# Two residual graph attention layers with layer norm and adjacency masks

A Trainium2 kernel in raw Bass, and a series of changes to it. Each change is traced through the code, then its result is given.

The sync queue streams the adjacency matrix through the four slots of `stage`, and the vector and GPSIMD engines turn the chunks into a byte `mask` that stays in SBUF for both layers. A first loop of `UNITS + 2` iterations pipelines layer 0: the scalar engine makes normalised rows and the tanh, the tensor engine transposes and multiplies, and the vector engine copies `pT` to `hT_sb` and builds `fg`. Each value block is stored in `gmat` as an fp16 high part by `make_hi` and a remainder by `make_lo`, while the power of two of each softmax weight scales mask blocks into the eight-slot `ring`. The tensor engine sums the products of `ring` and `gmat` in PSUM, and the vector engine collects each group of 512 rows, normalises it and prepares layer 1. Counting semaphores order everything between engines, and `link`, `mark` and `settle` order dependent instructions on one engine.

## The reference

~~~python
import numpy as np
import jax
import jax.numpy as jnp
def _softmax(x, axis=-1):
    return jax.nn.softmax(x, axis=axis)
def _gelu(x):
    return jax.nn.gelu(x, approximate=True)
def _silu(x):
    return jax.nn.silu(x)
def _sigmoid(x):
    return jax.nn.sigmoid(x)
def _layernorm(x, axis=-1, eps=1e-05):
    m = jnp.mean(x, axis=axis, keepdims=True)
    v = jnp.var(x, axis=axis, keepdims=True)
    return (x - m) / jnp.sqrt(v + eps)
def _scatter_add(tgt, idx, src, axis=0):
    return tgt.at[idx].add(src)
def _segment_sum(src, seg, n):
    return jax.ops.segment_sum(src, seg, n)
kernel_name = 'mk_adj_preln_d2_adj_r2_49934f'
def setup_inputs(seed: int=0):
    np.random.seed(seed)
    _w = jnp.asarray
    def _rec_inputs():
        import jax
        import jax.numpy as jnp
        _gk = jax.random.key(seed)
        x = -0.0006008 + 1.001 * jax.random.normal(jax.random.fold_in(_gk, 1), (4096, 128), jnp.float32)
        _a = jax.random.bernoulli(jax.random.fold_in(_gk, 2), 0.000488281, (4096, 4096))
        adj = _a.astype(jnp.int32)
        return (x, adj)
    x, adj = _rec_inputs()
    def _L0_gnn_setup():
        import jax, jax.numpy as jnp
        import numpy as np
        N, D_IN, D_OUT = (5000, 128, 128)
        key = jax.random.key(seed)
        k1, k2, k3, k4 = jax.random.split(key, 4)
        def xavier(k, shape, gain=1.414):
            fan_in, fan_out = (shape[0], shape[1])
            bound = gain * np.sqrt(6.0 / (fan_in + fan_out))
            return jax.random.uniform(k, shape, jnp.float32, -bound, bound)
        return {'input': jax.random.normal(k1, (N, D_IN), jnp.float32), 'adj': jax.random.randint(k2, (N, N), 0, 2, jnp.int32), 'M': N, 'W': xavier(k3, (D_IN, D_OUT)), 'b': jnp.zeros((D_OUT,), jnp.float32), 'a': xavier(k4, (D_OUT, 1))}
    _L0_gnn_all = _L0_gnn_setup()
    _L0_gnn_in = {k: v for k, v in _L0_gnn_all.items() if k in ('W', 'b', 'a')}
    del _L0_gnn_all
    def _L1_gnn_setup():
        import jax, jax.numpy as jnp
        import numpy as np
        KEEP_RATIO = 0.5
        TEMP = 1.0
        NEG_BIG = -9000000000000000.0
        N_NODE = 4096
        FEA_DIM = 128
        HID_DIM = 128
        key = jax.random.key(seed)
        ks = jax.random.split(key, 7)
        features = jax.random.normal(ks[0], (N_NODE, FEA_DIM), dtype=jnp.float32)
        adj = jax.random.randint(ks[1], (N_NODE, N_NODE), 0, 2, dtype=jnp.int32)
        W1 = jax.random.normal(ks[2], (HID_DIM, FEA_DIM), dtype=jnp.float32) * 0.001
        b1 = jax.random.normal(ks[3], (HID_DIM,), dtype=jnp.float32) * 0.001
        W2 = jax.random.normal(ks[4], (HID_DIM, FEA_DIM), dtype=jnp.float32) * 0.001
        Ww = jax.random.normal(ks[5], (1, HID_DIM), dtype=jnp.float32) * 0.001
        bw = jax.random.normal(ks[6], (1,), dtype=jnp.float32) * 0.001
        return {'features': features, 'adj': adj, 'W1': W1, 'b1': b1, 'W2': W2, 'Ww': Ww, 'bw': bw}
    _L1_gnn_all = _L1_gnn_setup()
    _L1_gnn_in = {k: v for k, v in _L1_gnn_all.items() if k in ('W1', 'b1', 'W2', 'Ww', 'bw')}
    del _L1_gnn_all
    return {'x': x, 'adj': adj, 'L0_gnn_W': _L0_gnn_in['W'], 'L0_gnn_b': _L0_gnn_in['b'], 'L0_gnn_a': _L0_gnn_in['a'], 'L1_gnn_W1': _L1_gnn_in['W1'], 'L1_gnn_b1': _L1_gnn_in['b1'], 'L1_gnn_W2': _L1_gnn_in['W2'], 'L1_gnn_Ww': _L1_gnn_in['Ww'], 'L1_gnn_bw': _L1_gnn_in['bw']}
def reference(x, adj, L0_gnn_W, L0_gnn_b, L0_gnn_a, L1_gnn_W1, L1_gnn_b1, L1_gnn_W2, L1_gnn_Ww, L1_gnn_bw):
    import jax
    import jax.numpy as jnp
    def _L0_gnn_ref(input, adj, M, W, b, a):
        import jax, jax.numpy as jnp
        import numpy as np
        N, D_IN, D_OUT = (5000, 128, 128)
        h = jnp.tanh(input @ W + b)
        inp = input @ W
        e = (h @ a)[:, 0]
        valid = jnp.sum(h, axis=1) != 0
        mask = (adj[:M] > 0) & valid[None, :]
        neg = jnp.asarray(-1e+30, h.dtype)
        scores = jnp.where(mask, e[None, :], neg)
        m = jnp.max(scores, axis=1, keepdims=True)
        w = jnp.where(mask, jnp.exp(scores - m), 0.0)
        denom = jnp.sum(w, axis=1, keepdims=True)
        att = w / jnp.maximum(denom, 1e-30)
        return att @ inp
    def _L1_gnn_ref(features, adj, W1, b1, W2, Ww, bw):
        import jax, jax.numpy as jnp
        import numpy as np
        KEEP_RATIO = 0.5
        TEMP = 1.0
        NEG_BIG = -9000000000000000.0
        N_NODE = 4096
        FEA_DIM = 128
        HID_DIM = 128
        s1 = features @ W1.T + b1
        s2 = features @ W2.T
        w = Ww[0]
        u = s1 @ w + bw[0]
        v = s2 @ w
        raw_att = u[:, None] + v[None, :]
        att = jnp.where(adj > 0, raw_att, NEG_BIG) * TEMP
        att = jax.nn.softmax(att, axis=1)
        prop_fea = att @ features
        adj_num = jnp.sum(adj, axis=1)
        adj_mask = (adj_num > 0).astype(features.dtype)[:, None]
        prop_fea = adj_mask * prop_fea + (1.0 - adj_mask) * features
        out = (1.0 - KEEP_RATIO) * prop_fea + KEEP_RATIO * features
        return out
    h = jnp.maximum(_layernorm(x, axis=-1), 0.0)
    x = x + _L0_gnn_ref(h, adj, 4096, L0_gnn_W, L0_gnn_b, L0_gnn_a)
    h = jnp.maximum(_layernorm(x, axis=-1), 0.0)
    x = x + _L1_gnn_ref(h, adj, L1_gnn_W1, L1_gnn_b1, L1_gnn_W2, L1_gnn_Ww, L1_gnn_bw)
    return x
_drawn_inputs = setup_inputs
def setup_inputs(seed=0):
    import zlib
    import numpy as np
    out = dict(_drawn_inputs(seed))
    spreads = {'L0_gnn_b': (0.0, 0.651)}
    factors = {'L1_gnn_W2': 175.775, 'L1_gnn_Ww': 182.468, 'L1_gnn_W1': 64.0, 'L1_gnn_b1': 64.0}
    for name, (base, spread) in spreads.items():
        noise = np.random.default_rng([zlib.crc32(name.encode()), seed]).standard_normal(out[name].shape)
        drawn = base * np.exp(spread * noise) if base else spread * noise
        out[name] = jnp.asarray(drawn.astype(out[name].dtype))
    for name, factor in factors.items():
        out[name] = (out[name] * factor).astype(out[name].dtype)
    return out
~~~

## The kernel

This version passes the check below.

~~~python
from contextlib import ExitStack
import concourse.bass as bass
from concourse import mybir
P = 128
N = 4096
D = 128
JB = N // P
GI = 512
GT = GI // P
NG = N // GI
CJ = 2
NCHUNK = NG * JB // CJ
CPG = JB // CJ
UNITS = JB // GT
STAGE = 4
RING = 8
E1 = D + 1
LN_EPS = 1e-5
NORM_MAX = float(D) ** 0.5
SPAN = 64.0
G_SCALE = (64.0, 1024.0)
TINY = 1e-37
F32 = mybir.dt.float32
F16 = mybir.dt.float16
BF16 = mybir.dt.bfloat16
I32 = mybir.dt.int32
U8 = mybir.dt.uint8
ALU = mybir.AluOpType
ACT = mybir.ActivationFunctionType
AX_X = mybir.AxisListType.X
RMAX = bass.bass_isa.ReduceOp.max
RADD = bass.bass_isa.ReduceOp.add
EXP_BITS = 0x7F800000
MANT_BITS = 0x007FFFFF
ONE_BITS = 0x3F800000
DVE_SLOTS = ((0, 3, 6), (0, 1, 3, 4, 6))
DVE_PER_GROUP = tuple(len(s) * JB // RING for s in DVE_SLOTS)
ACT_PER_GROUP = tuple(JB - n for n in DVE_PER_GROUP)
def scaled_count(layer, jb, of_dve):
    return sum(1 for j in range(jb + 1) if (j % RING in DVE_SLOTS[layer]) == of_dve)
def masks_due(unit):
    return min(NG * UNITS, unit + 1 + max(0, 8 - unit // 4))
def gat2_kernel(nc, x, adj_chunks, w0, b0, a0, w1, b1, w2, ww, bw, out):
    x_tiles = x.rearrange("(t p) d -> p t d", p=P)
    out_tiles = out.rearrange("(t p) d -> p t d", p=P)
    with ExitStack() as ctx:
        def sb(name, shape, dt):
            return ctx.enter_context(nc.sbuf_tensor(name, shape, dt))
        def sem(name):
            return ctx.enter_context(nc.semaphore(name))
        mask = sb("mask", [P, NG, JB * GI], U8)
        rows = sb("rows", [P, JB, D], F32)
        gmat = [sb(f"gmat{n}", [P, JB, 2 * E1], F16) for n in range(2)]
        stage = sb("stage", [P, STAGE, CJ * GI], I32)
        ring = sb("ring", [P, RING, GI], BF16)
        h_sb = sb("h_sb", [P, 2, GT, D], F32)
        hT_sb = sb("hT_sb", [P, GI], F32)
        thT_sb = sb("thT_sb", [P, GI], F32)
        fg = sb("fg", [P, GT, E1], F32)
        sums = sb("sums", [P, 2, GT, E1], F32)
        uprod = sb("uprod", [P, GT, D], F32)
        early = gmat[1][:].rearrange("p j e -> p (j e)").bitcast(F32)
        ident, w0_sb, w0n, ones, wwb = (early[:, n * P:(n + 1) * P] for n in range(5))
        w2w1b1 = early[:, 5 * P:5 * P + 2 * D + 1]
        a1 = sb("a1", [P, 2], F32)
        b0col = sb("b0col", [P, 1], F32)
        wwcol = sb("wwcol", [P, 1], F32)
        bwcol = sb("bwcol", [P, 1], F32)
        uv = sb("uv", [P, 2 * D + 1], F32)
        absw = sb("absw", [P, 2], F32)
        allw = sb("allw", [P, 2], F32)
        wexp = sb("wexp", [P, 2], F32)
        nrm = sb("nrm", [P, 4], F32)
        negc = sb("negc", [P, 1], F32)
        stats = sb("stats", [P, JB, 6], F32)
        meanvar = sb("meanvar", [P, JB, 2], F32)
        veps = sb("veps", [P, JB], F32)
        minus_half = sb("minus_half", [P, JB], F32)
        rstd = sb("rstd", [P, JB], F32)
        nbias = sb("nbias", [P, JB], F32)
        wgt = [sb(f"wgt{n}", [P, JB], F32) for n in range(2)]
        pow2 = [sb(f"pow2{n}", [P, JB], F32) for n in range(2)]
        frac = sb("frac", [P, JB], F32)
        gfrac = sb("gfrac", [P, JB], F32)
        rden = sb("rden", [P, 2, GT], F32)
        vdot = sb("vdot", [P, JB], F32)
        udot = sb("udot", [P, 4, JB], F32)
        rho = sb("rho", [P, JB], F32)
        hcoef = sb("hcoef", [P, GT], F32)
        acc = ctx.enter_context(nc.psum_tensor("acc", [P, 8, GI], F32))
        pT, pZ, pI, pE = (acc[:, 4 + n, :] for n in range(4))
        w_landed = sem("w_landed")
        x_landed = [sem(f"x_landed{n}") for n in range(4)]
        adj_landed = [sem(f"adj_landed{n}") for n in range(STAGE)]
        masked_dve = sem("masked_dve")
        masked_pool = sem("masked_pool")
        scaled_dve = sem("scaled_dve")
        scaled_act = sem("scaled_act")
        blocks_done = sem("blocks_done")
        acc_free = sem("acc_free")
        consts_ready = sem("consts_ready")
        absw_ready = sem("absw_ready")
        allw_ready = sem("allw_ready")
        wwb_ready = sem("wwb_ready")
        uv_summed = sem("uv_summed")
        uv_ready = sem("uv_ready")
        nrm_ready = sem("nrm_ready")
        nrm_root = sem("nrm_root")
        negc_ready = sem("negc_ready")
        w0n_ready = sem("w0n_ready")
        var_ready = sem("var_ready")
        rstd_ready = sem("rstd_ready")
        nbias_ready = sem("nbias_ready")
        h_ready = sem("h_ready")
        turned = sem("turned")
        hT_ready = sem("hT_ready")
        zi_done = sem("zi_done")
        th_ready = sem("th_ready")
        e_done = sem("e_done")
        wgt_ready = sem("wgt_ready")
        pow2_ready = sem("pow2_ready")
        fg_ready = sem("fg_ready")
        hi_ready = sem("hi_ready")
        lo_ready = sem("lo_ready")
        h2_ready = sem("h2_ready")
        vdot_ready = sem("vdot_ready")
        u_ready = sem("u_ready")
        rho_ready = sem("rho_ready")
        out_ready = sem("out_ready")
        out_landed = [sem(f"out_landed{n}") for n in range(2)]
        dve_step = sem("dve_step")
        pool_step = sem("pool_step")
        block = ctx.enter_context(nc.Block())
        @block.sync
        def _(sp):
            for q in range(4):
                sp.dma_start(rows[:, 8 * q:8 * q + 8, :], x_tiles[:, 8 * q:8 * q + 8, :]).then_inc(x_landed[q], 16)
            for s in range(STAGE):
                sp.dma_start(stage[:, s, :], adj_chunks[s]).then_inc(adj_landed[s], 16)
            with sp.Fori(1, NCHUNK // STAGE) as turn:
                for s in range(STAGE):
                    sp.wait_ge(masked_pool if s % 2 else masked_dve, (turn - 1) * 2 + s // 2 + 1)
                    sp.dma_start(stage[:, s, :], adj_chunks[bass.ds(turn * STAGE + s, 1), :, :].rearrange(
                        "o p c -> p (o c)")).then_inc(adj_landed[s], 16)
            for g in range(NG):
                sp.wait_ge(out_ready, GT * (g + 1))
                sp.dma_start(out_tiles[:, GT * g:GT * g + GT, :], sums[:, g % 2, :, 0:D]).then_inc(out_landed[g % 2], 16)
            for n in range(2):
                sp.wait_ge(out_landed[n], 16 * NG // 2)
        def make_mask(eng, c, done):
            eng.wait_ge(adj_landed[c % STAGE], 16 * (c // STAGE + 1))
            g, j = c // CPG, c % CPG * CJ
            eng.tensor_scalar(mask[:, g, j * GI:(j + CJ) * GI], stage[:, c % STAGE, :], 0, None,
                              ALU.is_gt).then_inc(done, 1)
        def mask_waits(eng, g, jb):
            c = g * CPG + jb // CJ
            eng.wait_ge(masked_pool if c % 2 else masked_dve, c // 2 + 1)
        @block.gpsimd
        def _(pool):
            step = [0]
            def link(ins):
                step[0] += 1
                ins.then_inc(pool_step, 1)
                pool.wait_ge(pool_step, step[0])
            pool.memset(minus_half[:], -0.5)
            pool.memset(ones, 1.0)
            link(pool.memset(ident, 0.0))
            link(pool.affine_select(out=ident, in_=ident, compare_op=ALU.not_equal, fill=1.0, base=0,
                                    pattern=[[-1, P]], channel_multiplier=1))
            pool.memset(a1[:, 1:2], 1.0).then_inc(consts_ready, 1)
            pool.wait_ge(absw_ready, 2)
            pool.partition_all_reduce(allw[:, 0:1], absw[:, 0:1], P, RMAX).then_inc(allw_ready, 1)
            pool.partition_all_reduce(allw[:, 1:2], absw[:, 1:2], P, RADD).then_inc(allw_ready, 1)
            pool.wait_ge(var_ready, 1)
            pool.tensor_tensor(rstd[:], veps[:], minus_half[:], ALU.pow).then_inc(rstd_ready, 1)
            def unit(v):
                if v < NG * UNITS:
                    make_mask(pool, 2 * v + 1, masked_pool)
            def norm_rows(g):
                cols = slice(GT * g, GT * g + GT)
                pool.wait_ge(var_ready, 2 + g)
                pool.tensor_tensor(rstd[:, cols], veps[:, cols], minus_half[:, cols], ALU.pow).then_inc(rstd_ready, 1)
            def row_shift(g):
                cols = slice(GT * g, GT * g + GT)
                pool.wait_ge(uv_ready, 1)
                pool.wait_ge(h2_ready, GT * (g + 1))
                link(pool.tensor_tensor(uprod[:], h_sb[:, g % 2, :, :],
                                        uv[:, D:2 * D].rearrange("p (o d) -> p o d", o=1).to_broadcast([P, GT, D]),
                                        ALU.mult))
                w = D // 2
                while w > 1:
                    link(pool.tensor_tensor(uprod[:, :, 0:w], uprod[:, :, 0:w], uprod[:, :, w:2 * w], ALU.add))
                    w //= 2
                link(pool.tensor_tensor(udot[:, 0, cols], uprod[:, :, 0], uprod[:, :, 1], ALU.add))
                link(pool.tensor_scalar(udot[:, 1, cols], udot[:, 0, cols], uv[:, 2 * D:2 * D + 1], bwcol[:, 0:1],
                                        ALU.add, ALU.add))
                pool.wait_ge(negc_ready, 1)
                link(pool.tensor_scalar(udot[:, 2, cols], udot[:, 1, cols], negc[:, 0:1], None, ALU.subtract))
                link(pool.tensor_tensor(udot[:, 3, cols], udot[:, 1, cols], udot[:, 2, cols], ALU.subtract))
                pool.tensor_scalar(udot[:, 3, cols], udot[:, 3, cols], negc[:, 0:1], None,
                                   ALU.subtract).then_inc(u_ready, 1)
            due = 0
            for v in range(NG * UNITS):
                while due < masks_due(v):
                    unit(due)
                    due += 1
                g, s = v // UNITS - 1, v % UNITS
                if g >= 0 and s == 2:
                    norm_rows(g)
                if g >= 0 and s == 6:
                    row_shift(g)
            norm_rows(NG - 1)
            row_shift(NG - 1)
        def scaled_waits(eng, layer, g, jb):
            n = (layer * NG + g) * JB + jb
            if layer == 0:
                mask_waits(eng, g, jb)
            eng.wait_ge(blocks_done, n + 1)
        @block.scalar
        def _(act):
            act.dma_start(w0_sb, w0).then_inc(w_landed, 16)
            act.dma_start(a1[:, 0:1], a0).then_inc(w_landed, 16)
            act.dma_start(b0col[:], b0).then_inc(w_landed, 16)
            act.dma_start(w2w1b1[:, 0:D], w2).then_inc(w_landed, 16)
            act.dma_start(w2w1b1[:, D:2 * D], w1).then_inc(w_landed, 16)
            act.dma_start(w2w1b1[:, 2 * D:2 * D + 1], b1).then_inc(w_landed, 16)
            act.dma_start(wwcol[:], ww).then_inc(w_landed, 16)
            act.dma_start(bwcol[:], bw.to_broadcast([P, 1])).then_inc(w_landed, 16)
            def make_h(b):
                if b >= 2:
                    act.wait_ge(turned, b - 1)
                act.wait_ge(x_landed[b // 2], 16)
                for t in range(GT):
                    r = GT * b + t
                    act.activation(h_sb[:, b % 2, t, :], rows[:, r, :], ACT.Relu, bias=nbias[:, r:r + 1],
                                   scale=rstd[:, r:r + 1]).then_inc(h_ready, 1)
            def make_tanh(b):
                act.wait_ge(zi_done, b + 1)
                if b >= 1:
                    act.wait_ge(e_done, b)
                act.activation(thT_sb[:], pZ, ACT.Tanh, bias=b0col[:, 0:1], scale=wexp[:, 0:1]).then_inc(th_ready, 1)
            def make_hi(n):
                layer, b = n // NG, n % NG
                act.wait_ge(fg_ready, n + 1)
                act.activation(gmat[layer][:, GT * b:GT * b + GT, 0:E1], fg[:], ACT.Copy).then_inc(hi_ready, 1)
            def scale(layer, g, jbs):
                for jb in jbs:
                    if jb % RING in DVE_SLOTS[layer]:
                        continue
                    act.wait_ge(pow2_ready, layer * NG + jb // GT + 1)
                    scaled_waits(act, layer, g, jb)
                    act.activation(ring[:, jb % RING, :], mask[:, g, jb * GI:(jb + 1) * GI], ACT.Copy,
                                   scale=pow2[layer][:, jb:jb + 1]).then_inc(scaled_act, 1)
            def make_h2(g, n):
                act.wait_ge(nbias_ready, 2 + g)
                for t in range(GT):
                    r = GT * g + t
                    act.activation(h_sb[:, g % 2, t, :], rows[:, r, :], ACT.Relu, bias=nbias[:, r:r + 1],
                                   scale=rstd[:, r:r + 1]).then_inc(h2_ready, 1)
            act.wait_ge(nbias_ready, 1)
            make_h(0)
            for it in range(UNITS + 2):
                if it + 1 < UNITS:
                    make_h(it + 1)
                if 1 <= it <= UNITS:
                    make_hi(it - 1)
                if it >= 2:
                    scale(0, 0, range(GT * (it - 2), GT * (it - 1)))
                if it < UNITS:
                    make_tanh(it)
                if it < UNITS:
                    act.wait_ge(e_done, it + 1)
                    act.activation(wgt[0][:, GT * it:GT * it + GT],
                                   pE.rearrange("p (c k) -> p c k", k=2)[:, 0:GT, 0], ACT.Exp).then_inc(wgt_ready, 1)
            act.wait_ge(nrm_ready, 2)
            act.activation(nrm[:, 2:4], nrm[:, 0:2], ACT.Sqrt).then_inc(nrm_root, 1)
            def layer0_rows(g, s):
                if s == 3:
                    if g >= 2:
                        act.wait_ge(u_ready, g - 1)
                        act.wait_ge(fg_ready, UNITS + g - 1)
                    act.wait_ge(turned, UNITS)
                    make_h2(g, g)
                if s == 5:
                    act.wait_ge(negc_ready, 1)
                    act.wait_ge(vdot_ready, GT * (g + 1))
                    act.activation(wgt[1][:, GT * g:GT * g + GT], vdot[:, GT * g:GT * g + GT], ACT.Exp,
                                   bias=negc[:, 0:1]).then_inc(wgt_ready, 1)
                if s == 6:
                    make_hi(UNITS + g)
                if s == 7 and g >= 1:
                    make_rho(g - 1)
            def make_rho(g):
                act.wait_ge(u_ready, g + 1)
                act.activation(rho[:, GT * g:GT * g + GT], udot[:, 3, GT * g:GT * g + GT],
                               ACT.Exp).then_inc(rho_ready, 1)
            def layer1_rows(g, s):
                if s == 1:
                    if g >= 2:
                        act.wait_ge(out_ready, GT * (g - 1))
                    else:
                        act.wait_ge(u_ready, NG)
                        act.wait_ge(fg_ready, 2 * UNITS)
                    make_h2(g, NG + g)
            for n in range(1, 2 * NG):
                layer, g = n // NG, n % NG
                for s in range(UNITS):
                    if n <= NG:
                        layer0_rows(n - 1, s)
                    else:
                        layer1_rows(n - 1 - NG, s)
                    scale(layer, g, range(GT * s, GT * s + GT))
                if n == NG:
                    make_rho(NG - 1)
            layer1_rows(NG - 1, 1)
        @block.vector
        def _(dve):
            step = [0]
            def mark(ins):
                step[0] += 1
                ins.then_inc(dve_step, 1)
            def settle():
                dve.wait_ge(dve_step, step[0])
            def link(ins):
                mark(ins)
                settle()
            dve.memset(nrm[:], 0.0).then_inc(acc_free, 2)
            for r in range(JB):
                if r % 8 == 0:
                    dve.wait_ge(x_landed[r // 8], 16)
                mark(dve.bn_stats(stats[:, r, :], rows[:, r, :]))
            settle()
            for r in range(JB):
                mark(dve.bn_aggr(meanvar[:, r, :], stats[:, r, :]))
            settle()
            dve.tensor_scalar(veps[:], meanvar[:, :, 1], LN_EPS, None, ALU.add).then_inc(var_ready, 1)
            dve.wait_ge(w_landed, 16 * 8)
            dve.tensor_reduce(absw[:, 0:1], w0_sb, AX_X, ALU.max, apply_absolute_value=True).then_inc(absw_ready, 1)
            dve.tensor_reduce(absw[:, 1:2], a1[:, 0:1], AX_X, ALU.max, apply_absolute_value=True).then_inc(absw_ready, 1)
            dve.wait_ge(allw_ready, 2)
            link(dve.tensor_scalar(wexp[:, 0:1].bitcast(I32), allw[:, 0:1].bitcast(I32), EXP_BITS, None,
                                   ALU.bitwise_and))
            link(dve.tensor_scalar(wexp[:, 1:2].bitcast(I32), wexp[:, 0:1].bitcast(I32), -1.0, float(254 << 23),
                                   ALU.mult, ALU.add))
            dve.tensor_scalar(w0n, w0_sb, wexp[:, 1:2], None, ALU.mult).then_inc(w0n_ready, 1)
            dve.wait_ge(consts_ready, 1)
            dve.tensor_scalar(wwb, ones, wwcol[:, 0:1], None, ALU.mult).then_inc(wwb_ready, 1)
            dve.wait_ge(rstd_ready, 1)
            dve.scalar_tensor_tensor(out=nbias[:], in0=meanvar[:, :, 0], scalar=-1.0, in1=rstd[:], op0=ALU.mult,
                                     op1=ALU.mult).then_inc(nbias_ready, 1)
            dve.wait_ge(uv_summed, 1)
            dve.tensor_copy(uv[:], acc[:, 0, 0:2 * D + 1]).then_inc(uv_ready, 1)
            dve.wait_ge(uv_ready, 1)
            link(dve.tensor_scalar(uprod[:, 0, :], uv[:, 0:D], 0.0, None, ALU.max))
            link(dve.tensor_scalar(uprod[:, 1, :], uv[:, 0:D], 0.0, None, ALU.min))
            dve.tensor_tensor_reduce(uprod[:, 2, :], uprod[:, 0, :], uprod[:, 0, :], 1.0, 0.0, ALU.mult, ALU.add,
                                     nrm[:, 0:1]).then_inc(nrm_ready, 1)
            dve.tensor_tensor_reduce(uprod[:, 3, :], uprod[:, 1, :], uprod[:, 1, :], 1.0, 0.0, ALU.mult, ALU.add,
                                     nrm[:, 1:2]).then_inc(nrm_ready, 1)
            def weigh(n):
                layer, b = n // NG, n % NG
                cols = slice(GT * b, GT * b + GT)
                w = wgt[layer]
                dve.wait_ge(wgt_ready, n + 1)
                if layer == 0:
                    link(dve.scalar_tensor_tensor(out=w[:, cols], in0=pE.rearrange("p (c k) -> p c k", k=2)[:, 0:GT, 1],
                                                  scalar=0.0, in1=w[:, cols], op0=ALU.not_equal, op1=ALU.mult))
                dve.tensor_scalar(pow2[layer][:, cols].bitcast(I32), w[:, cols].bitcast(I32), EXP_BITS, None,
                                  ALU.bitwise_and).then_inc(pow2_ready, 1)
                link(dve.tensor_scalar(frac[:, cols].bitcast(I32), w[:, cols].bitcast(I32), MANT_BITS, ONE_BITS,
                                       ALU.bitwise_and, ALU.bitwise_or))
                link(dve.tensor_scalar(gfrac[:, cols], frac[:, cols], G_SCALE[layer], None, ALU.mult))
                if n >= 1:
                    dve.wait_ge(hi_ready, n)
                    dve.wait_ge(lo_ready, n)
                f = gfrac[:, cols].rearrange("p (t o) -> p t o", o=1)
                mark(dve.tensor_copy(fg[:, :, D:E1], f))
                if layer == 0:
                    dve.wait_ge(zi_done, b + 1)
                    g = pI.rearrange("p (t d) -> p t d", t=GT)
                else:
                    g = h_sb[:, b % 2, :, :]
                settle()
                dve.tensor_tensor(fg[:, :, 0:D], g, f.to_broadcast([P, GT, D]), ALU.mult).then_inc(fg_ready, 1)
            def make_lo(n):
                layer, b = n // NG, n % NG
                dve.wait_ge(hi_ready, n + 1)
                tiles = gmat[layer][:, GT * b:GT * b + GT, :]
                dve.tensor_tensor(tiles[:, :, E1:2 * E1], fg[:], tiles[:, :, 0:E1], ALU.subtract).then_inc(lo_ready, 1)
            def scale(layer, g, jbs):
                for jb in jbs:
                    if jb % RING not in DVE_SLOTS[layer]:
                        continue
                    dve.wait_ge(pow2_ready, layer * NG + jb // GT + 1)
                    scaled_waits(dve, layer, g, jb)
                    dve.tensor_scalar(ring[:, jb % RING, :], mask[:, g, jb * GI:(jb + 1) * GI],
                                      pow2[layer][:, jb:jb + 1], None, ALU.mult).then_inc(scaled_dve, 1)
            def centre():
                dve.wait_ge(nrm_root, 1)
                link(dve.tensor_tensor(nrm[:, 0:1], nrm[:, 3:4], nrm[:, 2:3], ALU.subtract))
                dve.tensor_scalar(negc[:], nrm[:, 0:1], 0.5 * NORM_MAX, None, ALU.mult).then_inc(negc_ready, 1)
            def collect(n):
                dve.wait_ge(blocks_done, RING + JB * (n + 1))
                if n >= NG + 2:
                    dve.wait_ge(out_landed[n % 2], 16 * ((n - NG) // 2))
                b = 4 * (n % 2)
                dve.tensor_reduce(sums[:, n % 2, :, :],
                                  acc[:, b:b + GT, 0:2 * E1].rearrange("p t (h e) -> p t e h", h=2), AX_X,
                                  ALU.add).then_inc(acc_free, 1)
                dve.wait_ge(acc_free, 2 + n + 1)
            def layer0_rows(g, s):
                cols = slice(GT * g, GT * g + GT)
                rd = rden[:, g % 2, :]
                if s == 0:
                    collect(g)
                    link(dve.tensor_scalar(rd, sums[:, g % 2, :, D], TINY, None, ALU.max))
                    link(dve.reciprocal(rd, rd))
                    link(dve.tensor_scalar(rd, rd, wexp[:, 0:1], None, ALU.mult))
                    for t in range(GT):
                        mark(dve.scalar_tensor_tensor(out=rows[:, GT * g + t, :], in0=sums[:, g % 2, t, 0:D],
                                                      scalar=rden[:, g % 2, t:t + 1], in1=rows[:, GT * g + t, :],
                                                      op0=ALU.mult, op1=ALU.add))
                if s == 1:
                    settle()
                    for r in range(GT * g, GT * g + GT):
                        mark(dve.bn_stats(stats[:, r, :], rows[:, r, :]))
                    settle()
                    for r in range(GT * g, GT * g + GT):
                        mark(dve.bn_aggr(meanvar[:, r, :], stats[:, r, :]))
                    settle()
                    dve.tensor_scalar(veps[:, cols], meanvar[:, cols, 1], LN_EPS, None, ALU.add).then_inc(var_ready, 1)
                if s == 2:
                    dve.wait_ge(rstd_ready, 2 + g)
                    dve.scalar_tensor_tensor(out=nbias[:, cols], in0=meanvar[:, cols, 0], scalar=-1.0,
                                             in1=rstd[:, cols], op0=ALU.mult, op1=ALU.mult).then_inc(nbias_ready, 1)
                if s == 4:
                    dve.wait_ge(h2_ready, GT * (g + 1))
                    for t in range(GT):
                        r = GT * g + t
                        dve.tensor_tensor_reduce(hT_sb[:, t * D:(t + 1) * D], h_sb[:, g % 2, t, :], uv[:, 0:D], 1.0, 0.0, ALU.mult,
                                                 ALU.add, vdot[:, r:r + 1]).then_inc(vdot_ready, 1)
                    dve.wait_ge(vdot_ready, GT * (g + 1))
                if s == 6:
                    weigh(UNITS + g)
                if s == 7:
                    make_lo(UNITS + g)
            def layer1_rows(g, s):
                n = NG + g
                rd = rden[:, g % 2, :]
                if s == 1:
                    cols = slice(GT * g, GT * g + GT)
                    collect(n)
                    den = sums[:, n % 2, :, D]
                    link(dve.tensor_scalar(hcoef[:], den, 0.0, -0.5, ALU.is_gt, ALU.mult))
                    link(dve.tensor_scalar(hcoef[:], hcoef[:], 1.0, None, ALU.add))
                    dve.wait_ge(rho_ready, g + 1)
                    link(dve.tensor_tensor(rd, den, rho[:, cols], ALU.mult))
                    link(dve.tensor_scalar(rd, rd, TINY, None, ALU.max))
                    link(dve.reciprocal(rd, rd))
                    link(dve.scalar_tensor_tensor(out=rd, in0=rd, scalar=0.5, in1=rho[:, cols], op0=ALU.mult,
                                                  op1=ALU.mult))
                    for t in range(GT):
                        mark(dve.scalar_tensor_tensor(out=sums[:, n % 2, t, 0:D], in0=sums[:, n % 2, t, 0:D],
                                                      scalar=rden[:, g % 2, t:t + 1], in1=rows[:, GT * g + t, :],
                                                      op0=ALU.mult, op1=ALU.add))
                if s == 2:
                    settle()
                    dve.wait_ge(h2_ready, GT * (NG + g + 1))
                    for t in range(GT):
                        dve.scalar_tensor_tensor(out=sums[:, n % 2, t, 0:D], in0=h_sb[:, g % 2, t, :],
                                                 scalar=hcoef[:, t:t + 1], in1=sums[:, n % 2, t, 0:D],
                                                 op0=ALU.mult, op1=ALU.add).then_inc(out_ready, 1)
            due = 0
            for it in range(UNITS + 2):
                if 1 <= it <= UNITS:
                    weigh(it - 1)
                if it < UNITS:
                    dve.wait_ge(turned, it + 1)
                    if it >= 1:
                        dve.wait_ge(zi_done, it)
                    dve.tensor_copy(hT_sb[:], pT).then_inc(hT_ready, 1)
                if 1 <= it <= UNITS:
                    make_lo(it - 1)
                if it >= 2:
                    while due < masks_due(it - 2):
                        make_mask(dve, 2 * due, masked_dve)
                        due += 1
                    scale(0, 0, range(GT * (it - 2), GT * (it - 1)))
                elif it == 1:
                    while due < 2:
                        make_mask(dve, 2 * due, masked_dve)
                        due += 1
            centre()
            for n in range(1, 2 * NG):
                layer, g = n // NG, n % NG
                for s in range(UNITS):
                    while layer == 0 and due < masks_due(g * UNITS + s):
                        make_mask(dve, 2 * due, masked_dve)
                        due += 1
                    if n <= NG:
                        layer0_rows(n - 1, s)
                    else:
                        layer1_rows(n - 1 - NG, s)
                    scale(layer, g, range(GT * s, GT * s + GT))
            layer1_rows(NG - 1, 1)
            layer1_rows(NG - 1, 2)
        @block.tensor
        def _(pe):
            pe.nop().then_inc(blocks_done, RING)
            def products(layer, g, jbs, half):
                for jb in jbs:
                    of_dve = jb % RING in DVE_SLOTS[layer]
                    per = (DVE_PER_GROUP if of_dve else ACT_PER_GROUP)
                    base = 0 if layer == 0 else NG * per[0]
                    pe.wait_ge(scaled_dve if of_dve else scaled_act,
                               g * per[layer] + (base + scaled_count(layer, jb, of_dve)))
                    for t in range(GT):
                        mm = pe.matmul(acc[:, bass.ds(half + t, 1), 0:2 * E1].rearrange("p o e -> p (o e)"),
                                       ring[:, jb % RING, t * P:(t + 1) * P], gmat[layer][:, jb, :],
                                       start=(jb == 0), stop=(jb == JB - 1))
                    mm.then_inc(blocks_done, 1)
            def parts_ready(n):
                pe.wait_ge(hi_ready, n + 1)
                pe.wait_ge(lo_ready, n + 1)
            pe.wait_ge(wwb_ready, 1)
            pe.matmul(acc[:, 0, 0:2 * D + 1], wwb, w2w1b1, start=True, stop=True).then_inc(uv_summed, 1)
            pe.wait_ge(w0n_ready, 1)
            pe.wait_ge(consts_ready, 1)
            for it in range(UNITS + 2):
                b = it - 2
                if it < UNITS:
                    pe.wait_ge(h_ready, GT * (it + 1))
                    if it >= 1:
                        pe.wait_ge(hT_ready, it)
                    for t in range(GT):
                        mm = pe.transpose(pT[:, t * P:(t + 1) * P], h_sb[:, it % 2, t, :], ident)
                    mm.then_inc(turned, 1)
                if it >= 2:
                    if b == 0:
                        pe.wait_ge(uv_ready, 1)
                        pe.wait_ge(acc_free, 1)
                    parts_ready(b)
                    products(0, 0, range(GT * b, GT * b + 2), 0)
                if it < UNITS:
                    pe.wait_ge(hT_ready, it + 1)
                    if it >= 1:
                        pe.wait_ge(th_ready, it)
                        pe.wait_ge(fg_ready, it)
                    pe.matmul(pZ, w0n, hT_sb[:], start=True, stop=True)
                    for t in range(GT):
                        mm = pe.matmul(pI[:, t * P:(t + 1) * P], hT_sb[:, t * P:(t + 1) * P], w0n, start=True,
                                       stop=True)
                    mm.then_inc(zi_done, 1)
                if it >= 2:
                    products(0, 0, range(GT * b + 2, GT * b + 4), 0)
                if it < UNITS:
                    pe.wait_ge(th_ready, it + 1)
                    if it >= 1:
                        pe.wait_ge(pow2_ready, it)
                    for t in range(GT):
                        mm = pe.matmul(pE[:, 2 * t:2 * t + 2], thT_sb[:, t * P:(t + 1) * P], a1[:], start=True,
                                       stop=True)
                    mm.then_inc(e_done, 1)
            with pe.Fori(1, NG) as g:
                pe.wait_ge(acc_free, g + 1)
                products(0, g, range(JB), pe.snap((g % 2) * GT))
            pe.wait_ge(acc_free, NG + 1)
            for jb in range(JB):
                if jb % GT == 0:
                    parts_ready(UNITS + jb // GT)
                products(1, 0, [jb], 0)
            with pe.Fori(1, NG) as g:
                pe.wait_ge(acc_free, g + (NG + 1))
                products(1, g, range(JB), pe.snap((g % 2) * GT))
def kernel(x, adj, L0_gnn_W, L0_gnn_b, L0_gnn_a, L1_gnn_W1, L1_gnn_b1, L1_gnn_W2, L1_gnn_Ww, L1_gnn_bw):
    import numpy as np
    import concourse.bacc as bacc
    from concourse.bass_utils import run_bass_kernel_spmd
    a = np.asarray(adj).reshape(NG, GI, JB // CJ, CJ, P).transpose(0, 2, 4, 3, 1)
    arrays = {
        "x": np.asarray(x),
        "adj_chunks": np.ascontiguousarray(a).reshape(NCHUNK, P, CJ * GI),
        "w0": np.asarray(L0_gnn_W),
        "b0": np.asarray(L0_gnn_b).reshape(D, 1),
        "a0": np.asarray(L0_gnn_a),
        "w1": np.asarray(L1_gnn_W1),
        "b1": np.asarray(L1_gnn_b1).reshape(D, 1),
        "w2": np.asarray(L1_gnn_W2),
        "ww": np.asarray(L1_gnn_Ww).reshape(D, 1),
        "bw": np.asarray(L1_gnn_bw).reshape(1, 1),
    }
    nc = bacc.Bacc("TRN2", target_bir_lowering=False, num_devices=1, dynamic_dma_scratch_size=1024)
    args = [nc.dram_tensor(f"in_{k}", v.shape, mybir.dt.from_np(v.dtype), kind="ExternalInput").ap()
            for k, v in arrays.items()]
    out = nc.dram_tensor("out", (N, D), F32, kind="ExternalOutput").ap()
    gat2_kernel(nc, *args, out)
    r = run_bass_kernel_spmd(nc, [{f"in_{k}": v for k, v in arrays.items()}], core_ids=[0])
    return r.results[0]["out"]
~~~

## The check

Each version is built for the chip and then run in the instruction-level simulator with its race detector on. The run must end, and the outputs must be finite and agree with the reference within bounds. A version can fail by a data race (a PSUM bank conflict among them), a semaphore race, a deadlock, NaN or inf, wrong values, a read of memory that it has not written, or a refusal by the build. The simulator fills memory that was never written with NaN and refuses most reads of bytes that still belong to an earlier tile.

## Change 1, to the kernel above

~~~diff
--- before.py
+++ after.py
@@ -262,6 +262,8 @@
             for it in range(UNITS + 2):
                 if it + 1 < UNITS:
                     make_h(it + 1)
+                if it < UNITS:
+                    make_tanh(it)
                 if 1 <= it <= UNITS:
                     make_hi(it - 1)
                 if it >= 2:
@@ -474,13 +476,12 @@
             for it in range(UNITS + 2):
                 if 1 <= it <= UNITS:
                     weigh(it - 1)
+                    make_lo(it - 1)
                 if it < UNITS:
                     dve.wait_ge(turned, it + 1)
                     if it >= 1:
                         dve.wait_ge(zi_done, it)
                     dve.tensor_copy(hT_sb[:], pT).then_inc(hT_ready, 1)
-                if 1 <= it <= UNITS:
-                    make_lo(it - 1)
                 if it >= 2:
                     while due < masks_due(it - 2):
                         make_mask(dve, 2 * due, masked_dve)
~~~

The change adds a `make_tanh(it)` call ahead of `make_hi(it - 1)` in the scalar engine's first loop, keeping the later call, and moves `make_lo(it - 1)` ahead of the copy into `hT_sb`. Two things are to be checked: whether the waits on `zi_done`, `hT_ready` and `hi_ready` form no cycle, and whether each `th_ready` count matches a `thT_sb` that stays unchanged while `pe` reads it.

In iteration 1 the scalar engine now reaches `make_tanh(1)`, which waits for `zi_done` at 2, ahead of `make_hi(0)`. The tensor engine raises that 2 after `pe.wait_ge(hT_ready, it + 1)`, so it needs the second copy into `hT_sb`. The vector engine issues that copy after `make_lo(0)`, which waits for `hi_ready` at 1, and only `make_hi(0)` raises it. The waits do form a circle, in iteration 1.

Iteration 0 has no `make_hi` and no `make_lo`, and there `make_tanh(0)` is issued twice in succession. For `b = 0` its only wait is `zi_done` at 1, already met at the second call. No wait on `th_ready` stands between the two writes of `thT_sb`, and the Trainium skill's page "ScalarE: Activation LUTs" says back-to-back ACTIVATEs overlap. The first `th_ready` also releases the `pE` matmuls, which can read `thT_sb` during the second write.

Both calls store the same values, but a run that got past this point would stop at the circle. The checker meets the unordered write of `thT_sb` one iteration earlier, as a data race.

Verdict: it fails with a data race.

Result: the version failed with a data race.

~~~text
RaceCondition: Single-core race (core 0)
WRITE(thT_sb) without proper synchronization with prior op WRITE(thT_sb) which is Activation instruction #17, but this WRITE is only synchronized with Activation instructions through #12.
Prior Instruction I-515 : ACT Activation wait:S[zi_done]>=1 out=[dt.float32@thT_sb_set:[[512, 128], [1, 512]]] in=[dt.float32@acc_set+2560:[[4096, 128], [1, 512]], dt.float32@b0col_set:[[1, 128], [1, 1]], dt.float32@wexp_set:[[2, 128], [1, 1]], 0] func=ActivationFunctionType.Tanh  update:S[th_ready]++1
Current Instruction I-517 : ACT Activation wait:S[zi_done]>=1 out=[dt.float32@thT_sb_set:[[512, 128], [1, 512]]] in=[dt.float32@acc_set+2560:[[4096, 128], [1, 512]], dt.float32@b0col_set:[[1, 128], [1, 1]], dt.float32@wexp_set:[[2, 128], [1, 1]], 0] func=ActivationFunctionType.Tanh  update:S[th_ready]++1
~~~

## Change 2, to the kernel above

This one passes the check and is taken as given; a later change starts from it.

~~~diff
--- before.py
+++ after.py
@@ -523,7 +523,7 @@
                 pe.wait_ge(hi_ready, n + 1)
                 pe.wait_ge(lo_ready, n + 1)
             pe.wait_ge(wwb_ready, 1)
-            pe.matmul(acc[:, 0, 0:2 * D + 1], wwb, w2w1b1, start=True, stop=True).then_inc(uv_summed, 1)
+            pe.matmul(acc[:, 0, 0:2 * D + 1], wwb[:], w2w1b1[:], start=True, stop=True).then_inc(uv_summed, 1)
             pe.wait_ge(w0n_ready, 1)
             pe.wait_ge(consts_ready, 1)
             for it in range(UNITS + 2):
@@ -533,7 +533,7 @@
                     if it >= 1:
                         pe.wait_ge(hT_ready, it)
                     for t in range(GT):
-                        mm = pe.transpose(pT[:, t * P:(t + 1) * P], h_sb[:, it % 2, t, :], ident)
+                        mm = pe.transpose(pT[:, t * P:(t + 1) * P], h_sb[:, it % 2, t, :], ident[:])
                     mm.then_inc(turned, 1)
                 if it >= 2:
                     if b == 0:
@@ -546,9 +546,9 @@
                     if it >= 1:
                         pe.wait_ge(th_ready, it)
                         pe.wait_ge(fg_ready, it)
-                    pe.matmul(pZ, w0n, hT_sb[:], start=True, stop=True)
-                    for t in range(GT):
-                        mm = pe.matmul(pI[:, t * P:(t + 1) * P], hT_sb[:, t * P:(t + 1) * P], w0n, start=True,
+                    pe.matmul(pZ, w0n[:], hT_sb[:], start=True, stop=True)
+                    for t in range(GT):
+                        mm = pe.matmul(pI[:, t * P:(t + 1) * P], hT_sb[:, t * P:(t + 1) * P], w0n[:], start=True,
                                        stop=True)
                     mm.then_inc(zi_done, 1)
                 if it >= 2:
~~~

## Change 3, on top of change 2

~~~diff
--- before.py
+++ after.py
@@ -59,13 +59,16 @@
         fg = sb("fg", [P, GT, E1], F32)
         sums = sb("sums", [P, 2, GT, E1], F32)
         uprod = sb("uprod", [P, GT, D], F32)
-        early = gmat[1][:].rearrange("p j e -> p (j e)").bitcast(F32)
-        ident, w0_sb, w0n, ones, wwb = (early[:, n * P:(n + 1) * P] for n in range(5))
-        w2w1b1 = early[:, 5 * P:5 * P + 2 * D + 1]
+        ident = sb("ident", [P, P], F32)
+        w0_sb = sb("w0_sb", [P, D], F32)
+        w0n = sb("w0n", [P, D], F32)
         a1 = sb("a1", [P, 2], F32)
         b0col = sb("b0col", [P, 1], F32)
+        w2w1b1 = sb("w2w1b1", [P, 2 * D + 1], F32)
         wwcol = sb("wwcol", [P, 1], F32)
         bwcol = sb("bwcol", [P, 1], F32)
+        ones = sb("ones", [P, P], F32)
+        wwb = sb("wwb", [P, P], F32)
         uv = sb("uv", [P, 2 * D + 1], F32)
         absw = sb("absw", [P, 2], F32)
         allw = sb("allw", [P, 2], F32)
@@ -163,9 +166,9 @@
                 ins.then_inc(pool_step, 1)
                 pool.wait_ge(pool_step, step[0])
             pool.memset(minus_half[:], -0.5)
-            pool.memset(ones, 1.0)
-            link(pool.memset(ident, 0.0))
-            link(pool.affine_select(out=ident, in_=ident, compare_op=ALU.not_equal, fill=1.0, base=0,
+            pool.memset(ones[:], 1.0)
+            link(pool.memset(ident[:], 0.0))
+            link(pool.affine_select(out=ident[:], in_=ident[:], compare_op=ALU.not_equal, fill=1.0, base=0,
                                     pattern=[[-1, P]], channel_multiplier=1))
             pool.memset(a1[:, 1:2], 1.0).then_inc(consts_ready, 1)
             pool.wait_ge(absw_ready, 2)
@@ -187,11 +190,10 @@
                 link(pool.tensor_tensor(uprod[:], h_sb[:, g % 2, :, :],
                                         uv[:, D:2 * D].rearrange("p (o d) -> p o d", o=1).to_broadcast([P, GT, D]),
                                         ALU.mult))
-                w = D // 2
-                while w > 1:
-                    link(pool.tensor_tensor(uprod[:, :, 0:w], uprod[:, :, 0:w], uprod[:, :, w:2 * w], ALU.add))
-                    w //= 2
-                link(pool.tensor_tensor(udot[:, 0, cols], uprod[:, :, 0], uprod[:, :, 1], ALU.add))
+                last = None
+                for t in range(GT):
+                    last = pool.tensor_reduce(udot[:, 0, GT * g + t:GT * g + t + 1], uprod[:, t, :], AX_X, ALU.add)
+                link(last)
                 link(pool.tensor_scalar(udot[:, 1, cols], udot[:, 0, cols], uv[:, 2 * D:2 * D + 1], bwcol[:, 0:1],
                                         ALU.add, ALU.add))
                 pool.wait_ge(negc_ready, 1)
@@ -218,7 +220,7 @@
             eng.wait_ge(blocks_done, n + 1)
         @block.scalar
         def _(act):
-            act.dma_start(w0_sb, w0).then_inc(w_landed, 16)
+            act.dma_start(w0_sb[:], w0).then_inc(w_landed, 16)
             act.dma_start(a1[:, 0:1], a0).then_inc(w_landed, 16)
             act.dma_start(b0col[:], b0).then_inc(w_landed, 16)
             act.dma_start(w2w1b1[:, 0:D], w2).then_inc(w_landed, 16)
@@ -262,12 +264,12 @@
             for it in range(UNITS + 2):
                 if it + 1 < UNITS:
                     make_h(it + 1)
+                if it < UNITS:
+                    make_tanh(it)
                 if 1 <= it <= UNITS:
                     make_hi(it - 1)
                 if it >= 2:
                     scale(0, 0, range(GT * (it - 2), GT * (it - 1)))
-                if it < UNITS:
-                    make_tanh(it)
                 if it < UNITS:
                     act.wait_ge(e_done, it + 1)
                     act.activation(wgt[0][:, GT * it:GT * it + GT],
@@ -335,16 +337,16 @@
             settle()
             dve.tensor_scalar(veps[:], meanvar[:, :, 1], LN_EPS, None, ALU.add).then_inc(var_ready, 1)
             dve.wait_ge(w_landed, 16 * 8)
-            dve.tensor_reduce(absw[:, 0:1], w0_sb, AX_X, ALU.max, apply_absolute_value=True).then_inc(absw_ready, 1)
+            dve.tensor_reduce(absw[:, 0:1], w0_sb[:], AX_X, ALU.max, apply_absolute_value=True).then_inc(absw_ready, 1)
             dve.tensor_reduce(absw[:, 1:2], a1[:, 0:1], AX_X, ALU.max, apply_absolute_value=True).then_inc(absw_ready, 1)
             dve.wait_ge(allw_ready, 2)
             link(dve.tensor_scalar(wexp[:, 0:1].bitcast(I32), allw[:, 0:1].bitcast(I32), EXP_BITS, None,
                                    ALU.bitwise_and))
             link(dve.tensor_scalar(wexp[:, 1:2].bitcast(I32), wexp[:, 0:1].bitcast(I32), -1.0, float(254 << 23),
                                    ALU.mult, ALU.add))
-            dve.tensor_scalar(w0n, w0_sb, wexp[:, 1:2], None, ALU.mult).then_inc(w0n_ready, 1)
+            dve.tensor_scalar(w0n[:], w0_sb[:], wexp[:, 1:2], None, ALU.mult).then_inc(w0n_ready, 1)
             dve.wait_ge(consts_ready, 1)
-            dve.tensor_scalar(wwb, ones, wwcol[:, 0:1], None, ALU.mult).then_inc(wwb_ready, 1)
+            dve.tensor_scalar(wwb[:], ones[:], wwcol[:, 0:1], None, ALU.mult).then_inc(wwb_ready, 1)
             dve.wait_ge(rstd_ready, 1)
             dve.scalar_tensor_tensor(out=nbias[:], in0=meanvar[:, :, 0], scalar=-1.0, in1=rstd[:], op0=ALU.mult,
                                      op1=ALU.mult).then_inc(nbias_ready, 1)
@@ -474,13 +476,12 @@
             for it in range(UNITS + 2):
                 if 1 <= it <= UNITS:
                     weigh(it - 1)
+                    make_lo(it - 1)
                 if it < UNITS:
                     dve.wait_ge(turned, it + 1)
                     if it >= 1:
                         dve.wait_ge(zi_done, it)
                     dve.tensor_copy(hT_sb[:], pT).then_inc(hT_ready, 1)
-                if 1 <= it <= UNITS:
-                    make_lo(it - 1)
                 if it >= 2:
                     while due < masks_due(it - 2):
                         make_mask(dve, 2 * due, masked_dve)
~~~

The change gives the `early` views their own SBUF tensors, sums `uprod` with `tensor_reduce`, moves `make_tanh` ahead of `make_hi`, and moves `make_lo` ahead of the `hT_sb` copy. Two things are to be checked: whether all tensors, with `mask` and both `gmat` buffers, fit in a partition of SBUF, and whether the waits on `zi_done`, `hT_ready` and `hi_ready` form no cycle.

In the version it starts from, the six setup operands were views of `gmat[1]`. As tensors, `ident`, `w0_sb`, `w0n`, `ones` and `wwb` take 512 bytes per partition each and `w2w1b1` takes 1,028. With `mask` at 131,072, the two `gmat` at 33,024, `rows` and `stage` at 16,384 each and the others, the declarations through `nbias` total 227,704 bytes. The Trainium skill's page "SBUF — State Buffer" gives 224 KiB, or 229,376 bytes, and takes the DMA scratch out of it; `dynamic_dma_scratch_size=1024` takes 1,024. At most 648 bytes are left for the 1,584 still to be declared, so space runs out in the list that begins with `wgt = [sb(f"wgt{n}", [P, JB], F32) for n in range(2)]`.

The waits hold a second fault. In iteration 1 `make_tanh(1)` needs `zi_done` at 2, which needs `hT_ready` at 2. That copy follows `make_lo(0)`, which needs `hi_ready` at 1 from `make_hi(0)`, now behind `make_tanh(1)`. The `sb` calls come before `nc.Block()` is entered, so the build refuses the kernel before any engine's instruction exists.

Verdict: the build refuses it.

Result: the version was refused by the build.

~~~text
AssertionError: ran out of SBUF while allocating tensor wgt1 (dt.float32[128, 32]); need 128B, have 64B (base=229280, top=229344)
  line 597, in kernel: gat2_kernel(nc, *args, out)
  line 84, in gat2_kernel: wgt = [sb(f"wgt{n}", [P, JB], F32) for n in range(2)]
  line 48, in sb: return ctx.enter_context(nc.sbuf_tensor(name, shape, dt))
~~~

## Change 4, to the kernel above

~~~diff
--- before.py
+++ after.py
@@ -474,13 +474,12 @@
             for it in range(UNITS + 2):
                 if 1 <= it <= UNITS:
                     weigh(it - 1)
+                    make_lo(it - 1)
                 if it < UNITS:
                     dve.wait_ge(turned, it + 1)
                     if it >= 1:
                         dve.wait_ge(zi_done, it)
                     dve.tensor_copy(hT_sb[:], pT).then_inc(hT_ready, 1)
-                if 1 <= it <= UNITS:
-                    make_lo(it - 1)
                 if it >= 2:
                     while due < masks_due(it - 2):
                         make_mask(dve, 2 * due, masked_dve)
~~~

The change moves `make_lo(it - 1)` in the vector engine's first loop from after the copy of `pT` into `hT_sb` to directly after `weigh(it - 1)`. Two things are to be checked: whether `make_hi(it - 1)` can raise `hi_ready` without needing the `hT_ready` increment that now follows `make_lo`, and whether `fg` holds block `it - 1` until both halves of `gmat[0]` are written.

Take `it = 3`. `weigh(2)` waits for `wgt_ready` at 3, the scalar engine's last activation of iteration 2, issued after `e_done` at 3; the tensor engine has then finished its iteration 2. Before `make_hi(2)` the scalar engine has only `make_h(4)`, which waits for `x_landed[2]` and for `turned` at 3, raised in that finished iteration. `make_hi(2)` waits for `fg_ready` at 3, raised at the end of `weigh(2)`. So `hi_ready` reaches 3 with three copies into `hT_sb`, and the fourth may follow `make_lo(2)`. Its `turned` at 4 needs `h_ready` at 16 and `hT_ready` at 3, both supplied by earlier iterations.

`fg` is a single buffer. `make_hi(2)` reads it after `fg_ready` at 3, and `make_lo(2)` reads it after `hi_ready` at 3, which follows the completed `fg` writes. The next writer, `weigh(3)`, waits for `hi_ready` and `lo_ready` at 3 before `mark(dve.tensor_copy(fg[:, :, D:E1], f))`. `parts_ready` waits for both halves before the products read them. The displaced copy touches only `pT` and `hT_sb`, which `make_lo` does not use.

Verdict: it passes the check.

Result: the version passed the check.
